# A change to a kernel

A Trainium2 kernel in raw Bass. Each change is traced through the code before it is run; then its result is given, and at the end why.

## The inputs

From the reference program:

~~~python
kernel_name = 'mk_decoder_postln_d1_seqx_r8_2ddfc9'
~~~

The reference program's inputs, by name, type and shape:

~~~text
x: float32 [16, 128, 256]
ctx_2048: float32 [16, 128, 256]
mask_Bx1xSxS_fk0: float32 [16, 1, 128, 128]
L0_attn_Wqkv: float32 [768, 256]
L0_attn_bqkv: float32 [768]
L0_attn_Wo: float32 [256, 256]
L0_attn_bo: float32 [256]
L0_xattn_Wq: float32 [256, 256]
L0_xattn_Wk: float32 [256, 256]
L0_xattn_Wv: float32 [256, 256]
L0_xattn_Wo: float32 [256, 256]
L0_xattn_gate: float32 [1, 32, 1, 1]
L0_ffn_wq: float32 [256, 2048]
L0_ffn_bq: float32 [2048]
L0_ffn_wk: float32 [256, 2048]
L0_ffn_bk: float32 [2048]
L0_ffn_wv: float32 [256, 2048]
L0_ffn_bv: float32 [2048]
L0_ffn_wo: float32 [2048, 256]
L0_ffn_bo: float32 [256]
L0_ffn_ln1_w: float32 [256]
L0_ffn_ln1_b: float32 [256]
L0_ffn_ln2_w: float32 [256]
L0_ffn_ln2_b: float32 [256]
L0_ffn_w_gate: float32 [256, 4]
L0_ffn_we1: float32 [4, 256, 256]
L0_ffn_be1: float32 [4, 256]
L0_ffn_we2: float32 [4, 256, 256]
L0_ffn_be2: float32 [4, 256]
~~~

## The kernel

This version passes the check below. Parts that the changes do not touch are left out, as marked.

~~~python
from contextlib import ExitStack
import numpy as np
import concourse.bass as bass
from concourse import mybir
F32 = mybir.dt.float32
F32R = mybir.dt.float32r
BF16 = mybir.dt.bfloat16
ALU = mybir.AluOpType
ACT = mybir.ActivationFunctionType
AX = mybir.AxisListType
EPS = 1e-5
VIA = {False: lambda t, i: False, True: lambda t, i: False}
FMAX = 3.4028234663852886e38
NB, S, D = 16, 128, 256
PAIRS_Q = [0, 0, 0, 1, 1, 2]
PAIRS_K = [0, 1, 2, 0, 1, 0]
class Lane:
    def __init__(self):
        self.todo, self.cur, self.rest = [], None, 0
    def busy(self):
        return self.cur is not None or len(self.todo) > 0
    def tick(self, force=False):
        self.rest -= 1
        if self.rest > 0 and not force:
            return
        while self.cur is not None or self.todo:
            if self.cur is None:
                self.cur = self.todo.pop(0)()
            r = next(self.cur, 0)
            if r:
                self.rest = r
                return
            self.cur = None
class Prog:
    def __init__(self, nc, ctx):
        self.nc, self.ctx = nc, ctx
        self.q = {e: [] for e in ("pe", "dve", "act", "pool", "sp")}
        self.sems, self.count, self.seen = {}, {}, {}
    def sem(self, name):
        if name not in self.sems:
            self.sems[name] = self.ctx.enter_context(self.nc.semaphore(name))
            self.count[name] = 0
        return self.sems[name]
    def wait(self, eng, toks):
        for t in toks:
            if t is None:
                continue
            name, v = t
            if self.seen.get((eng, name), 0) < v:
                self.seen[(eng, name)] = v
                s = self.sem(name)
                self.q[eng].append(lambda e, s=s, v=v: e.wait_ge(s, v))
    def op(self, eng, fn, waits=(), inc=None, by=1):
        self.wait(eng, waits)
        if inc is None:
            self.q[eng].append(fn)
            return None
        s = self.sem(inc)
        self.count[inc] += by
        self.q[eng].append(lambda e: fn(e).then_inc(s, by))
        return (inc, self.count[inc])
    def dma(self, out, in_, waits, inc, eng="sp"):
        return self.op(eng, lambda e: e.dma_start(out, in_), waits, inc, 16)
    def emit(self):
        with self.nc.Block() as block:
            def run(name):
                def body(e):
                    for f in self.q[name]:
                        f(e)
                return body
            block.sync(run("sp"))
            block.gpsimd(run("pool"))
            block.scalar(run("act"))
            block.vector(run("dve"))
            block.tensor(run("pe"))
def mm3(P, out, lh, ll, rh, rl, waits, start, stop, inc=None, skip=False):
    tok = None
    for n, (a, b) in enumerate(((lh, rh), (lh, rl), (ll, rh))):
        tok = P.op("pe", lambda e, a=a, b=b, n=n: e.matmul(
            out, a, b, start=start and n == 0, stop=stop and n == 2, skip_group_check=skip),
            waits if n == 0 else (), inc if n == 2 else None)
    return tok
def program(nc, I, out, phases=4, nchunks=8):
    ctx = ExitStack()
    P = Prog(nc, ctx)
    def sb(name, shape, dt=F32, st=ctx):
        return st.enter_context(nc.sbuf_tensor(name, shape, dt))
    bank = [ctx.enter_context(nc.psum_tensor(f"bank{k}", [128, 512], F32)) for k in range(8)]
    free = [() for _ in range(8)]
    X = sb("X", [128, NB, D])
# ... lines 91 to 97 left out
    ve = sb("ve", [128, 8])
    rstd = sb("rstd", [128, 8])
    loads = [P.dma(ident[:, :], I["c_ident"], (), "ld_c"),
             P.dma(causal[:, :], I["c_causal"], (), "ld_c"),
             P.dma(causalT[:, :], I["c_causalT"], (), "ld_c")]
    t_c = loads[-1]
    xv = I["x"].rearrange("b p d -> p b d")
    t_x = [P.dma(X[:, 2 * c:2 * c + 2, :], xv[:, 2 * c:2 * c + 2, :], (), f"ld_x{c}") for c in range(8)]
    t_idb = P.op("dve", lambda e: e.tensor_copy(identb[:, :], ident[:, :]), [t_c], "k_dve")
    t_half = P.op("dve", lambda e: e.memset(mhalf[:, :], -0.5), (), "k_dve")
    xdone = {b: (t_x[b // 2],) for b in range(NB)}
    ln_n = [0]
    ln_free = [() for _ in range(8)]
    z_free = [()]
    def layernorm(src, srcw, dst, dstw, name):
        k = ln_n[0] % 8
        ln_n[0] += 1
        t = P.op("dve", lambda e: e.bn_stats(stat[:, k, :], src), [*srcw, *ln_free[k]], "ln_dve")
        t = P.op("dve", lambda e: e.bn_aggr(mv[:, k, :], stat[:, k, :]), [t], "ln_dve")
        t = P.op("dve", lambda e: e.tensor_scalar(ve[:, k:k + 1], mv[:, k, 1:2], EPS, None, ALU.add), [t], "ln_dve")
        t = P.op("pool", lambda e: e.tensor_tensor(rstd[:, k:k + 1], ve[:, k:k + 1], mhalf[:, 0:1], ALU.pow),
                 [t, t_half], "ln_pool")
        def last():
            t2 = P.op("dve", lambda e: e.tensor_scalar(dst, src, mv[:, k, 0:1], rstd[:, k:k + 1],
                                                       ALU.subtract, ALU.mult), [t, *dstw], name)
            ln_free[k] = (t2,)
            return t2
        return last
    st_ab = ExitStack()
    STK = sb("stk", [128, 320, 128], BF16, st_ab)
    VPOOL = sb("vpool", [128, 256, 32], F32, st_ab)
    XTh_ = [sb(f"XTh{i}", [128, 2, 256], F32R, st_ab) for i in range(2)]
    XTl_ = [sb(f"XTl{i}", [128, 2, 256], F32R, st_ab) for i in range(2)]
    ab = sb("ab", [128, 2, 256], F32, st_ab)
    tt = sb("tt", [128, 4, 256], F32, st_ab)
    y = sb("y", [128, 2, 256], F32, st_ab)
    z = sb("z", [128, D], F32, st_ab)
    PB = [sb(f"PB{i}", [128, 3, 2, 256], BF16, st_ab) for i in range(2)]
    PT = [sb(f"PT{i}", [128, 512], F32, st_ab) for i in range(3)]
    R = sb("R", [128, 256], F32, st_ab)
    ON = sb("ON", [128, 256], F32, st_ab)
    OS = sb("OS", [128, 256], F32, st_ab)
    OTh = sb("OTh", [128, 256], F32R, st_ab)
    OTl = sb("OTl", [128, 256], F32R, st_ab)
    sc = {"ab": (), "pb": [(), ()], "npb": 0, "y": (), "tt": (), "bank7": False, "ab_held": False}
    xt_free = [(), ()]
    pt_free = [() for _ in range(3)]
    smallf = {"R": (), "ON": (), "OT": (), "XB": ()}
    ahead_lane, split_lane, end_lane, shift_lane, init_lane = Lane(), Lane(), Lane(), Lane(), Lane()
    lanes = (ahead_lane, split_lane, end_lane, shift_lane, init_lane)
    xnext = {}
    pv_done = {}
    B_STACK = [(i + 3) % 5 for i in range(5)]
    B_VP = [("s", 0, 160), ("a", 0, 192), ("s", 1, 224), ("a", 1, 128), ("s", 2, 96), ("a", 2, 0), ("s", 3, 32), ("a", 3, 64)]
    def drain(which):
        while any(l.busy() for l in which):
            for l in which:
                l.tick(True)
    def small_layer(L, nd, nh, adapter, st):
        nI = nh // 8
        w = 32 // nI
        half = nd // 2
        NQ = 32 if adapter else 16
        KR = 128 if adapter else 99
        KS_ = 128 if adapter else 96
        kinds = ("s", "a") if adapter else ("s",)
        U = (2 if adapter else 1) * 2 * nI
        UU = 2 * nI
        NBUF = 5 if adapter else 10
        NVP = 4 if adapter else 10
        CH = 2
        NCH = nchunks
        nkt = 3 if adapter else 2
        tens = ("q", "k", "a")[:nkt]
        def s_(n, shape, dt=F32):
            return sb(L + "_" + n, shape, dt, st)
        Wh = s_("Wh", [128, 2, 1024], F32R)
        Wl = s_("Wl", [128, 2, 1024], F32R)
        if adapter:
            tabs = s_("tabs", [128, 3, 128])
        else:
            tabs = VPOOL[:, 224:248, :].rearrange("p (t a) b -> p t (a b)", t=6)
        if adapter:
            QS = [STK[:, 64 * j:64 * j + 32, :] for j in B_STACK]
            KS = [STK[:, 64 * j + 32:64 * j + 48, :] for j in B_STACK]
            AS = [STK[:, 64 * j + 48:64 * j + 64, :] for j in B_STACK]
            VP = {k: [None] * NVP for k in kinds}
            for k, i, o in B_VP:
                VP[k][i] = VPOOL[:, o:o + 32, :]
            Wst = [VPOOL[:, 160 + 32 * n:192 + 32 * n, :].rearrange("p a b -> p (a b)") for n in range(2)]
        else:
            QS = [STK[:, 32 * i:32 * i + 16, :] for i in range(NBUF)]
            KS = [STK[:, 32 * i + 16:32 * i + 32, :] for i in range(NBUF)]
            VP = {"s": [VPOOL[:, 16 * i:16 * i + 16, :] for i in range(NVP)]}
            AS = None
# ... lines 193 to 200 left out
        if adapter:
            CX = s_("CX", [128, 2, 256])
            MK = [s_(f"MK{i}", [128, 2, 128]) for i in range(2)]
            MT = [s_(f"MT{i}", [128, 2, 128]) for i in range(2)]
# ... lines 205 to 209 left out
        RW = {k: 3 * nd + (6 if adapter and k == "q" else 0) for k in tens}
        DR = {k: [nc.dram_tensor(f"{L}dr{k}{i}", [2, RW[k] * nh * 128], BF16, kind="Internal").ap()
                  for i in range(2)] for k in tens}
        DS = [nc.dram_tensor(f"{L}ds{i}", [len(kinds), 3 * nh, 128], BF16, kind="Internal").ap() for i in range(2)]
# ... lines 214 to 223 left out
        def split_weights():
            for n in range(2):
                ns = slice(n * 1024, n * 1024 + 1024)
                twh = P.op("act", lambda e, n=n, ns=ns: e.activation(Whf[:, ns], Wst[n], ACT.Copy), [tw], "w_act")
                twl = P.op("dve", lambda e, n=n, ns=ns: e.tensor_tensor(Wlf[:, ns], Wst[n], Whf[:, ns].bitcast(F32), ALU.subtract),
                           [twh], "w_dve")
            wtok[:] = [twh, twl]
            if adapter:
                wtok.append(P.op("act", lambda e: e.activation(tg[:, :], gt[:, :], ACT.Tanh), [tw_g], "w_act"))
# ... lines 233 to 252 left out
        def from_a(bufs):
            out_ = []
            for p in bufs:
                last = [b for b in range(2 * nchunks) if b % 10 == p]
                if last:
                    if ("A", "s", last[-1]) not in pv_done:
                        return None
                    out_.append(pv_done[("A", "s", last[-1])])
            return out_ + [wtok_a[1]]
        def init_stack(i):
            p = 2 * B_STACK[i]
            while from_a((p, p + 1)) is None:
                yield 1
            fr = from_a((p, p + 1))
            ts = [P.op("pool", lambda e, T=T: e.memset(T, 0.0), fr, "z_pool") for T in (QS[i], KS[i], AS[i])]
            yield 1
            for T, r in ((KS, 48), (AS, 51)):
                for g in (0, 64):
                    t_ones[i] = P.dma(T[i][g + r:g + r + 3, :, :], ot[0:3, :], [ts[-1]], f"ld_o{i}")
            for k in tens:
                stack_free[(k, i)] = (ts[-1],)
        def init_vp(k, i, o):
            bufs = (o // 16, o // 16 + 1) if o < 160 else ()
            while from_a(bufs) is None or (o == 224 and ("A", 2 * nchunks - 1) not in xnext):
                yield 1
            more = (*a_last["bo"], *a_last["tabs"]) if o == 224 else ()
            vp_free[(k, i)] = (P.op("pool", lambda e: e.memset(VP[k][i], 0.0), [wtok[1], *more, *from_a(bufs)], "z_pool"),)
            yield 1
# ... lines 281 to 284 left out
        def dr_sem(k, i):
            if not adapter:
                return f"dr_{k}{i}"
            p = 2 * B_STACK[i]
            return {"q": f"dr_q{p}", "k": f"dr_k{p}", "a": f"dr_q{p + 1}"}[k]
        st_ready = {}
        cx_free = [()]
        mk_free = [() for _ in range(2)]
        mask_used = {}
        v_ready, m_ready, mt_ready, c_ready = {}, {}, {}, {}
        def load_small(c):
            i = c % 2
            c_ready[c] = P.dma(CX[:, :, :], I["ctx"].rearrange("b p d -> p b d")[:, 2 * c:2 * c + 2, :],
                               cx_free[0], "ld_cx")
        def load_mask(c):
            i = c % 2
            m_ready[c] = P.dma(MK[i][:, :, :], I["mask"].rearrange("b o p k -> p (b o) k")[:, 2 * c:2 * c + 2, :],
                               mk_free[i], f"ld_mk{i}")
        def pieces(c):
            out_ = []
            i2 = c % 2
            g = 6
            xt, xt_last, t_mk = {}, {}, {}
            def transpose_in(n):
                for b in range(2):
                    src = CX[:, b, :] if n else X[:, 2 * c + b, :]
                    sw = (c_ready[c],) if n else xdone[2 * c + b]
                    for t in range(2):
                        tk = P.op("pe", lambda e, t=t, src=src, b=b: e.transpose(
                            bank[g][:, t * 256 + b * 128:t * 256 + b * 128 + 128], src[:, t * 128:t * 128 + 128], ident[:, :]),
                            [*sw, *free[g], t_c], "xt_pe" if (b, t) == (1, 1) else None)
                if n:
                    cx_free[0] = (tk,)
                    if c + 1 < NCH:
                        load_small(c + 1)
                gh = XTh[n][:, :, :].rearrange("p a b -> p (a b)")
                gl = XTl[n][:, :, :].rearrange("p a b -> p (a b)")
                yield 1
                t1 = P.op("act", lambda e: e.activation(gh, bank[g][:, :], ACT.Copy), [tk, *xt_free[n]], "xt_act")
                yield 1
                t2 = P.op("dve", lambda e: e.tensor_tensor(gl, bank[g][:, :], gh.bitcast(F32), ALU.subtract),
                          [t1, *xt_free[n]], "xt_dve")
                free[g] = (t2,)
                xt[n] = (t1, t2)
                yield 1
            def masks():
                while c >= 2 and c - 2 not in mask_used:
                    yield 1
                for b in range(2):
                    tk = P.op("pe", lambda e, b=b: e.transpose(bank[g][:, b * 128:b * 128 + 128], MK[i2][:, b, :], ident[:, :]),
                              [t_mk[0], *free[g], t_c], "mt_pe" if b else None)
                yield 1
                t1 = P.op("act", lambda e: e.activation(MT[i2][:, :, :].rearrange("p a b -> p (a b)"), bank[g][:, 0:256], ACT.Copy),
                          [tk, *mask_used.get(c - 2, ())], "mt_act")
                free[g] = (t1,)
                mt_ready[c] = (t1, t_mk[0])
            def clamp():
                mkf = MK[i2][:, :, :].rearrange("p a b -> p (a b)")
                t_mk[0] = P.op("dve", lambda e: e.tensor_scalar(mkf, mkf, -FMAX, None, ALU.max), [m_ready[c]], "mk_dve")
                yield 1
            def project(ti):
                k = tens[ti]
                n = 1 if ti == 2 else 0
                col0 = 0 if ti == 0 else 256
                for hf in range(2):
                    for t in range(2):
                        cs = slice(col0 + hf * 128, col0 + hf * 128 + 128)
                        tk = mm3(P, bank[g][:, hf * 256:hf * 256 + 256], Wh[:, t, cs], Wl[:, t, cs],
                                 XTh[n][:, t, :], XTl[n][:, t, :], [*wtok, *xt[n], *free[g]],
                                 t == 0, t == 1, "pj_pe" if (hf, t) == (1, 1) else None)
                    yield 1
                while sc["ab_held"]:
                    yield 1
                sc["ab_held"] = True
                tev = []
                for hf in range(2):
                    if adapter:
                        f = lambda e, hf=hf: e.activation(ab[:, hf, :], bank[g][:, hf * 256:hf * 256 + 256], ACT.Copy,
                                                          scale=1.0 if ti else float(1.0 / np.sqrt(8.0)))
                    else:
                        f = lambda e, hf=hf: e.activation(ab[:, hf, :], bank[g][:, hf * 256:hf * 256 + 256], ACT.Identity,
                                                          bias=bcol[:, 2 * ti + hf:2 * ti + hf + 1])
                    tev.append(P.op("act", f, [tk, *sc["ab"]] + ([] if adapter else [tw_b]), "ab_act"))
                free[g] = (tev[-1],)
                split_lane.todo.append(lambda: split(ti, k, tev[1]))
                yield 2
            def split(ti, k, te):
                pb = sc["npb"] % 2
                sc["npb"] += 1
                if ti == 2:
                    src, e2 = ab, te
                else:
                    src = y
                    v3 = lambda a: a.rearrange("p (b s) -> p b s", b=2)
                    tc = 0 if ti == 0 or adapter else 3
                    v4 = lambda a: a.rearrange("p f (b s) -> p (f b) s", b=2)
                    cosb = tabs[:, tc, :].unsqueeze(1).to_broadcast([128, 4, 128])
                    for hf in range(2):
                        sinb = tabs[:, tc + 1 + hf, :].unsqueeze(1).to_broadcast([128, 2, 128])
                        p1 = P.op("pool", lambda e, hf=hf, sinb=sinb: e.tensor_tensor(
                            v3(tt[:, hf, :]), v3(ab[:, 1 - hf, :]), sinb, ALU.mult), [te, *sc["tt"], tw_t], "rp_pool")
                    d1 = P.op("dve", lambda e: e.tensor_tensor(v4(tt[:, 2:4, :]), v4(ab[:, :, :]), cosb, ALU.mult),
                              [te, *sc["tt"], tw_t], "rp_dve")
                    sc["ab"] = (p1, d1)
                    if not adapter:
                        a_last["tabs"] = (p1, d1)
                    sc["ab_held"] = False
                    e2 = P.op("pool", lambda e: e.tensor_tensor(y[:, :, :], tt[:, 2:4, :], tt[:, 0:2, :], ALU.add),
                              [d1, p1, *sc["y"]], "rp_pool")
                    sc["tt"] = (e2,)
                    yield 2
                h1 = P.op("act", lambda e: e.activation(PB[pb][:, 0, :, :], src[:, :, :], ACT.Copy),
                          [e2, *sc["pb"][pb]], "sp_act")
                h2 = P.op("pool", lambda e: e.tensor_tensor(y[:, :, :], src[:, :, :], PB[pb][:, 0, :, :], ALU.subtract),
                          [h1, *sc["y"]], "sp_pool")
                if ti == 2:
                    sc["ab"] = (h2,)
                    sc["ab_held"] = False
                yield 2
                h3 = P.op("act", lambda e: e.activation(PB[pb][:, 1, :, :], y[:, :, :], ACT.Copy), [h2], "sp_act")
                h4 = P.op("pool", lambda e: e.tensor_tensor(PB[pb][:, 2, :, :], y[:, :, :], PB[pb][:, 1, :, :], ALU.subtract),
                          [h3], "sp_pool")
                sc["y"] = (h4,)
                yield 1
                dr = DR[k][i2]
                wv = dr[:, 0:3 * nd * nh * 128].rearrange("b (a p t) -> b p a t", a=6, p=128)
                for b in range(2):
                    twr = P.dma(wv[b], PB[pb][:, :, :, b * 128:b * 128 + 128].rearrange("p a f t -> p (a f) t"),
                                [h4], f"dw_{k}{i2}")
                sc["pb"][pb] = (twr,)
                yield 2
                rows = dr.rearrange("b (r c) -> b r c", c=nh * 128)
                for b in range(2):
                    i3 = (2 * c + b) % NBUF
                    while (k, i3) not in stack_free:
                        yield 1
                    fr = stack_free.pop((k, i3))
                    T = {"q": QS, "k": KS, "a": AS}[k][i3]
# ... lines 423 to 436 left out
            def values(n, b):
                k = kinds[n]
                bi = (2 * c + b) % NVP
                while (k, bi) not in vp_free:
                    yield 1
                fr = vp_free.pop((k, bi))
                for t in range(2):
                    xs = slice(b * 128, b * 128 + 128)
                    tk = mm3(P, bank[g][:, 0:256], XTh[n][:, t, xs], XTl[n][:, t, xs], Wh[:, t, 512:768], Wl[:, t, 512:768],
                             [*xt[n], *wtok, *free[g]], t == 0, t == 1, "v_pe" if t else None)
                if b:
                    xt_free[n] = (tk,)
                yield 1
                vv = VP[k][bi][:, :, :].rearrange("p (g i) x -> p g i x", i=nI)
                src = bank[g][:, 0:256].rearrange("p (g i x) -> p g i x", i=nI, x=nd)
                for i in range(nI):
                    t1 = P.op("act", lambda e, i=i: e.activation(vv[:, :, i, w * i:w * i + w], src[:, :, i, :], ACT.Copy),
                              [tk, *fr], "v_act")
                free[g] = (t1,)
                v_ready[(k, 2 * c + b)] = t1
                yield 2
            if adapter:
                out_ += [lambda: transpose_in(1)]
            out_ += [lambda: transpose_in(0), lambda: project(0), lambda: project(1)]
            if adapter:
                out_ += [lambda: project(2), clamp, masks]
            for n in range(nkt - 1):
                for b in range(2):
                    out_.append(lambda n=n, b=b: values(n, b))
            return out_
        s_red, pv_last, shift_ready, o_done = {}, {}, {}, {}
        nmf = [(), ()]
        nmT_free = [(), ()]
        nmb_free = [()]
        def unit_of(u):
            b, r = divmod(u, U)
            kd, r = divmod(r, UU)
            t, i = divmod(r, nI)
            return b, kd, t, i, [(nh // 2) * t + nI * j + i for j in range(4)]
        def kst(kd):
            return (KS, AS)[kd] if adapter else KS
        def max_unit(u):
            b, kd, t, i, hs = unit_of(u)
            c, bb = divmod(b, 2)
            i3 = b % NBUF
            ts = slice(0, 128)
            kb = u % 2
            wt = [st_ready[("q", b)], st_ready[("a" if kd else "k", b)], t_ones[i3], *free[kb]]
            for j, h in enumerate(hs):
                tk = P.op("pe", lambda e, j=j, h=h: e.matmul(
                    bank[kb][:, j * 128:j * 128 + 128], QS[i3][0:KS_, h, ts], kst(kd)[i3][0:KS_, h % 16, ts],
                    start=True, stop=True), wt, "s_pe" if j == 3 else None)
            while nmf[b % 2] is None:
                shift_lane.tick(True)
            m = nm[b % 2]
            dst = m[:, kd, t, i, :]
            if kd == 0:
                mk = MK[c % 2][:, bb, :] if adapter else causal[:, :]
                mw = mt_ready[c] if adapter else (t_c,)
                for j in range(4):
                    sl = bank[kb][:, j * 128:j * 128 + 128]
                    tr = P.op("dve", lambda e, j=j, sl=sl: e.tensor_tensor_reduce(
                        out=sl, in0=sl, in1=mk, scale=-1.0, scalar=FMAX, op0=ALU.add, op1=ALU.min,
                        accum_out=dst[:, j:j + 1]), [tk, *mw, *nmf[b % 2]], "m_dve" if j == 3 else None)
            else:
                tr = P.op("dve", lambda e: e.tensor_reduce(dst, bank[kb][:, :].rearrange("p (a b) -> p a b", a=4),
                                                           AX.X, ALU.max, negate=True), [tk, *nmf[b % 2]], "m_dve")
            free[kb] = (tr,)
            if b % 2 == 1 and u % U == UU - 1:
                mk_free[c % 2] = (tr,)
            if u % U == U - 1:
                nmf[b % 2] = None
                shift_lane.todo.append(lambda: shift(b, tr))
        def shift(b, tr):
            c, bb = divmod(b, 2)
            i3 = b % NBUF
            nk = len(kinds)
            W_ = nk * nh
            src = nm[b % 2][:, :, :, :, :]
            t1 = None
            for kd in range(nk):
                for t in range(2):
                    o = t * (nh // 2)
                    t1 = P.op("dve", lambda e, kd=kd, t=t, o=o: e.tensor_copy(
                        nr[:, kd, o:o + nh // 2].rearrange("p (j i) -> p i j", j=4), src[:, kd, t, :, :]),
                        [tr, *nmb_free[0]], "sh_dve")
            nmf[b % 2] = (t1,)
            t2 = P.op("dve", lambda e: e.tensor_copy(nmb[:, :, 0, :], nr[:, :, :]), [t1, *nmb_free[0]], "sh_dve")
            t3 = P.op("dve", lambda e: e.tensor_tensor(nb[:, :, :], nr[:, :, :], nmb[:, :, 0, :], ALU.subtract), [t2], "sh_dve")
            t4 = P.op("dve", lambda e: e.tensor_copy(nmb[:, :, 1, :], nb[:, :, :]), [t3], "sh_dve")
            t5 = P.op("dve", lambda e: e.tensor_tensor(nmb[:, :, 2, :], nb[:, :, :], nmb[:, :, 1, :], ALU.subtract), [t4], "sh_dve")
            yield 2
            while sc["bank7"]:
                yield 1
            sc["bank7"] = True
            g = 7
            gv = bank[g][:, :].bitcast(BF16)
            for kd in range(nk):
                tk = P.op("pe", lambda e, kd=kd: e.transpose(gv[0:3 * nh, kd * 128:kd * 128 + 128],
                                                             nmb[:, kd, :, :].rearrange("p a b -> p (a b)"), identb[:, :]),
                          [t5, t_idb, *free[g]], "sh_pe" if kd == nk - 1 else None)
            nmb_free[0] = (tk,)
            yield 1
            nT = nmT[b % 2]
            ta = P.op("act", lambda e: e.activation(nT[:, :, :].rearrange("p a b -> p (a b)"), gv[0:3 * nh, 0:nk * 128], ACT.Copy),
                      [tk, *nmT_free[b % 2]], "sh_act")
            free[g] = (ta,)
            sc["bank7"] = False
            ds = DS[b % 2]
            td = P.dma(ds.rearrange("k p t -> p k t"), nT[:, :, :], [ta], f"ds{L}{b % 2}")
            nmT_free[b % 2] = (td,)
            yield 1
            dv = ds.rearrange("k (p h) t -> (k p) h t", p=3)
            for hg in range(2 if adapter else 1):
                row = 64 * hg + 48 if adapter else 96
                td = P.dma(QS[i3][row:row + 3 * nk, 16 * hg:16 * hg + 16, :], dv[:, 16 * hg:16 * hg + 16, :], [td],
                           f"dsh{L}{b % 2}")
            shift_ready[b] = td
        def via_pool(t, i):
            return VIA[adapter](t, i)
        def main_unit(u):
            b, kd, t, i, hs = unit_of(u)
            c, bb = divmod(b, 2)
            i3 = b % NBUF
            ts = slice(0, 128)
            kb = 2 + u % 2
            for j, h in enumerate(hs):
                tk = P.op("pe", lambda e, j=j, h=h: e.matmul(
                    bank[kb][:, j * 128:j * 128 + 128], kst(kd)[i3][0:KR, h % 16, ts], QS[i3][0:KR, h, ts],
                    start=True, stop=True), [shift_ready[b], t_ones[i3], *free[kb]], "t_pe" if j == 3 else None)
            pi = u % 3
            if kd == 0:
                mk = (MT[c % 2][:, bb, :] if adapter else causalT[:, :]).unsqueeze(1).to_broadcast([128, 4, 128])
                v4 = lambda a: a.rearrange("p (a b) -> p a b", a=4)
                mw = mt_ready[c] if adapter else (t_c,)
                if via_pool(t, i):
                    tm = P.op("act", lambda e: e.activation(PT[pi][:, :], bank[kb][:, :], ACT.Copy), [tk, *pt_free[pi]], "mt_act")
                    free[kb] = (tm,)
                    tm = P.op("pool", lambda e: e.tensor_tensor(v4(PT[pi][:, :]), v4(PT[pi][:, :]), mk, ALU.add),
                              [tm, *mw], "mt_pool")
                    return pi, tm
                tm = P.op("dve", lambda e: e.tensor_tensor(v4(PT[pi][:, :]), v4(bank[kb][:, :]), mk, ALU.add),
                          [tk, *pt_free[pi], *mw], "mt_dve")
                free[kb] = (tm,)
                te = P.op("act", lambda e: e.activation(PT[pi][:, :], PT[pi][:, :], ACT.Exp), [tm], "e_act")
            else:
                te = P.op("act", lambda e: e.activation(PT[pi][:, :], bank[kb][:, :], ACT.Exp), [tk, *pt_free[pi]], "e_act")
                free[kb] = (te,)
            return te
        def late_exp(pi, tm):
            return P.op("act", lambda e: e.activation(PT[pi][:, :], PT[pi][:, :], ACT.Exp), [tm], "e_act")
        def pv_unit(u, te):
            b, kd, t, i, hs = unit_of(u)
            ob = 4 + (b * len(kinds) + kd) % 2
            k = kinds[kd]
            bi = b % NVP
            first = (t, i) == (0, 0)
            last = (t, i) == (1, nI - 1)
            wt = [te, v_ready[(k, b)], t_one, *free[ob]]
            pi = u % 3
            for den in range(2):
                for j, h in enumerate(hs):
                    lw = ones[:, i, :] if den else VP[k][bi][:, h, :]
                    cs = den * 256 + t * 128
                    tk = P.op("pe", lambda e, j=j, lw=lw, cs=cs, den=den: e.matmul(
                        bank[ob][32 * j:32 * j + 32, cs:cs + 128], lw, PT[pi][:, j * 128:j * 128 + 128],
                        start=first and den == 0, stop=last and den == 1, skip_group_check=True),
                        wt, "pv_pe" if (den, j) == (1, 3) else None)
            pt_free[pi] = (tk,)
# ... lines 606 to 615 left out
        def normalise(b, kd, ob, tk):
# ... lines 617 to 620 left out
                          [tk, *smallf["R"]], "n_dve")
                yield 1
            if adapter and kd:
                for t in range(2):
                    sl = slice(t * 128, t * 128 + 128)
                    t2 = P.op("dve", lambda e, t=t, sl=sl: e.scalar_tensor_tensor(
                        out=ON[:, sl], in0=bank[ob][:, sl], scalar=tg[:, t:t + 1], in1=R[:, sl],
                        op0=ALU.mult, op1=ALU.mult), [t1, wtok[2], *smallf["ON"]], "n_dve")
            else:
                t2 = P.op("dve", lambda e: e.tensor_tensor(dst[:, :], bank[ob][:, 0:256], R[:, :], ALU.mult),
                          [t1, *smallf["ON"], *smallf["XB"]], "n_dve")
            free[ob] = (t2,)
            smallf["R"] = (t2,)
            if adapter and kd == 0:
                yield 1
                return
            if adapter:
                t2 = P.op("pool", lambda e: e.tensor_tensor(ON[:, :], ON[:, :], OS[:, :], ALU.add), [t2], "n_pool")
                yield 1
                t3 = P.op("act", lambda e: e.activation(OTh[:, :], ON[:, :], ACT.Copy), [t2, *smallf["OT"]], "n_act")
                t4 = P.op("pool", lambda e: e.tensor_tensor(OTl[:, :], ON[:, :], OTh[:, :].bitcast(F32), ALU.subtract),
                          [t3, *smallf["OT"]], "n_pool")
            else:
                for t in range(2):
                    sl = slice(t * 128, t * 128 + 128)
                    t3 = P.op("act", lambda e, t=t, sl=sl: e.activation(OTh[:, sl], ON[:, sl], ACT.Identity,
                                                                        bias=bcol[:, 4 + t:5 + t]),
                              [t2, *smallf["OT"]], "n_act")
                for t in range(2):
                    sl = slice(t * 128, t * 128 + 128)
                    t4 = P.op("dve", lambda e, t=t, sl=sl: e.scalar_tensor_tensor(
                        out=OTl[:, sl], in0=ON[:, sl], scalar=bcol[:, 4 + t:5 + t], in1=OTh[:, sl].bitcast(F32),
                        op0=ALU.add, op1=ALU.subtract), [t3, *smallf["OT"]], "n_dve")
            smallf["ON"] = (t3, t4)
            if adapter:
                resid = X[:, b, :]
                rw = xdone[b]
            else:
                resid = OS[:, :]
                rw = (P.op("pool", lambda e: e.tensor_tensor(OS[:, :], X[:, b, :], bo, ALU.add),
                           [*xdone[b], tw_bo, *smallf["XB"]], "xb_pool"),)
                a_last["bo"] = rw
            yield 5 if adapter else 5
            toks = (t3, t4)
            while sc["bank7"]:
                yield 1
            sc["bank7"] = True
            g = 7
            for t in range(2):
                sl = slice(t * 128, t * 128 + 128)
                tk = mm3(P, bank[g][:, 0:256], OTh[:, sl], OTl[:, sl], Wh[:, t, 768:1024], Wl[:, t, 768:1024],
                         [*toks, *free[g]], t == 0, t == 1, "wo_pe" if t else None)
            smallf["OT"] = (tk,)
            yield 1
            tz_ = P.op("dve", lambda e: e.tensor_tensor(z[:, :], bank[g][:, 0:256], resid, ALU.add),
                       [tk, *rw, *z_free[0]], "z_dve")
            free[g] = (tz_,)
            sc["bank7"] = False
            smallf["XB"] = (tz_,)
            fin = layernorm(z[:, :], (tz_,), X[:, b, :], (), "ln_dve")
            yield 1
            tx = fin()
            z_free[0] = (tx,)
            xdone[b] = (tx,)
            xnext[(L, b)] = True
            if adapter:
                saved[b] = P.dma(x2d[b], X[:, b, :], [tx], f"sv{b // 4}")
        NU = NCH * 2 * U
        LAG = U + (12 if adapter else 8)
        ahead = 1 if adapter else 2
        if adapter:
            load_small(0)
            for c in range(min(2, NCH)):
                load_mask(c)
        else:
            for c in range(min(ahead, NCH)):
                ahead_lane.todo += pieces(c)
            drain(lanes)
        delay = 6 if adapter else 0
        pend = {}
        def force():
            for l in lanes:
                l.tick(True)
        def step(s):
            r = s % (2 * U)
            if s < NU and r == delay and s // (2 * U) + ahead < NCH:
                ahead_lane.todo += pieces(s // (2 * U) + ahead)
            if s < NU:
                b, kd = s // U, s % U // UU
                while ("q", b) not in st_ready or ("ak"[kd == 0], b) not in st_ready or (adapter and b // 2 not in mt_ready):
                    force()
                max_unit(s)
            shift_lane.tick()
            end_lane.tick()
            ahead_lane.tick()
            split_lane.tick()
            v = s - LAG
            if 0 <= v < NU:
                while v // U not in shift_ready:
                    shift_lane.tick(True)
                    end_lane.tick(True)
                pend[v] = main_unit(v)
            if isinstance(pend.get(v - 1, ("",))[0], int):
                pend[v - 1] = late_exp(*pend[v - 1])
            end_lane.tick()
            ahead_lane.tick()
            split_lane.tick()
            if 0 <= v - 2 < NU:
                b, kd = (v - 2) // U, (v - 2) % U // UU
                while (kinds[kd], b) not in v_ready or free[4 + (b * len(kinds) + kd) % 2] is None:
                    force()
                pv_unit(v - 2, pend.pop(v - 2))
            shift_lane.tick()
# ... lines 734 to 739 left out
            if adapter and s < NU:
                if r == 0 and 2 <= c < NCH:
                    load_mask(c)
        return dict(step=step, n=NU, steps=NU + LAG + 3, pieces=pieces, split_weights=split_weights, wtok=wtok,
                    init=init_q if adapter else None)
    x2d = nc.dram_tensor("x2", [NB, 128, 256], F32, kind="Internal").ap()
    saved = {}
    layer_free, wtok_a, a_last = [], [], {}
    LA = small_layer("A", 16, 16, False, st_ab)
    wtok_a.extend(LA["wtok"])
    LB = small_layer("B", 8, 32, True, st_ab) if phases >= 2 else None
# ... lines 751 to 792 left out
    def norm(b):
        fins[b] = layernorm(src[:, c * n + b, :], xdone[c * n + b], XN[:, b, :], xn_free[b], "xn_dve")
    def norm2(b):
        tn[b] = fins[b]()
# ... lines 797 to 820 left out
def big_attention(P, nc, I, st, st2, sb, bank, free, X, xdone, ident, causal, t_c, layernorm, layer_free, x2d, saved, nb):
    L = "C"
    enter = tuple(layer_free)
    def s_(n, shape, dt=F32):
        return sb(L + "_" + n, shape, dt, st)
    def k_(n, shape, dt=F32):
        return sb(L + "_" + n, shape, dt, st2)
    W = 2048
    Wh = [k_(f"Wh{i}", [128, W], F32R) for i in range(2)]
    Wl = [k_(f"Wl{i}", [128, W], F32R) for i in range(2)]
    XN = k_("XN", [128, 4, 256])
    XF = k_("XF", [128, 2, 512])
# ... lines 833 to 843 left out
    QK = [s_(f"QK{i}", [128, 2, 512]) for i in range(3)]
    V = [s_(f"V{i}", [128, 4, 256]) for i in range(2)]
    Pt = [s_(f"P{i}", [128, 512]) for i in range(2)]
    PT = s_("PT", [128, 512])
# ... lines 848 to 861 left out
    def load_half(src, n, dst, sem, waits):
        return P.dma(dst, src[:, n * 1024:n * 1024 + 1024], waits, sem)
    def split_half(i, n, src, waits):
        ns = slice(n * 1024, n * 1024 + 1024)
        a = P.op("act", lambda e: e.activation(Wh[i][:, ns], src, ACT.Copy), waits, "w_act")
        b = P.op("dve", lambda e: e.tensor_tensor(Wl[i][:, ns], src, Wh[i][:, ns].bitcast(F32), ALU.subtract), [a], "w_dve")
        wt.setdefault(i, ())
        wt[i] += (a, b)
        return b
    gs = [0]
    def gb():
        gs[0] ^= 1
        g = 6 + gs[0]
        def fr(t=None):
            if t is None:
                return free[g]
            free[g] = (t,)
        return g, fr
# ... lines 880 to 892 left out
    def prepare(c):
        return normed_transposed(P, L, c, 4, X, xdone, wcol, t_w, XN, xn_free, XF, XTh[0], XTl[0],
                                 lambda: (*xt_free[0], *xf_free[0]), bank, gb, ident, t_c, layernorm)
# ... lines 896 to 937 left out
    def scores(u):
        qi, kb, qk = u % 2, u % 2, u % 3
        for b in range(4):
            bs = slice(b * 128, b * 128 + 128)
            tk = P.op("pe", lambda e, bs=bs: e.matmul(bank[kb][:, bs], QK[qk][:, 0, bs], QK[qk][:, 1, bs],
                                                      start=True, stop=True),
                      [ready[(u, 0)], ready[(u, 1)], *free[kb]], "s_pe" if b == 3 else None)
        qk_free[qk] = (tk,)
        for b in range(4):
            sl = bank[kb][:, b * 128:b * 128 + 128]
            tr = P.op("dve", lambda e, b=b, sl=sl: e.tensor_tensor_reduce(
                out=sl, in0=sl, in1=causal[:, :], scale=-1.0, scalar=FMAX, op0=ALU.add, op1=ALU.min,
                accum_out=nm[qi][:, b:b + 1]), [tk, *nmf[qi]], "m_dve" if b == 3 else None)
        return tr
    def exps(u, tr):
        qi = kb = u % 2
        for b in range(4):
            bs = slice(b * 128, b * 128 + 128)
            te = P.op("act", lambda e, b=b, bs=bs: e.activation(Pt[qi][:, bs], bank[kb][:, bs], ACT.Exp, scale=-1.0,
                                                                bias=nm[qi][:, b:b + 1], accum_out=sm[qi][:, b:b + 1]),
                      [tr, *p_free[qi], *smf[qi]], "e_act" if b == 3 else None)
        free[kb] = (te,)
        nmf[qi] = (te,)
        return te
    def soft(u, te):
        qi = u % 2
        td = P.op("dve", lambda e: e.reciprocal(rc[qi][:, :], sm[qi][:, :]), [te, *smf[qi]], "r_dve")
        tp = P.op("pool", lambda e: e.tensor_tensor(
            Pt[qi][:, :].rearrange("p (a b) -> p a b", a=4), Pt[qi][:, :].rearrange("p (a b) -> p a b", a=4),
            rc[qi][:, :].unsqueeze(2).to_broadcast([128, 4, 128]), ALU.mult), [td], "r_pool")
        smf[qi] = (tp,)
        return tp
    def turn(u, tp):
        qi = u % 2
        for b in range(4):
            bs = slice(b * 128, b * 128 + 128)
            tk = P.op("pe", lambda e, bs=bs: e.transpose(bank[2][:, bs], Pt[qi][:, bs], ident[:, :]),
                      [tp, t_c, *free[2]], "t_pe" if b == 3 else None)
        p_free[qi] = (tk,)
        ta = P.op("act", lambda e: e.activation(PT[:, :], bank[2][:, :], ACT.Copy), [tk, *pt_free[0]], "pt_act")
        free[2] = (ta,)
        return ta
    def pv(u, c, ta):
        hp, hh = divmod(u % 16, 2)
        h = 2 * hp + hh
        for b in range(4):
            bs = slice(b * 128, b * 128 + 128)
            tk = P.op("pe", lambda e, b=b, bs=bs: e.matmul(bank[3][:, bs], V[hp % 2][:, b, hh * 128:hh * 128 + 128],
                                                           PT[:, bs], start=True, stop=True),
                      [ta, ready[("v", c, hp, 0)], ready[("v", c, hp, 1)], *free[3]], "pv_pe" if b == 3 else None)
        pt_free[0] = (tk,)
# ... lines 989 to 997 left out
    def outp(u, toks):
        hp, hh = divmod(u % 16, 2)
        cs = slice(1536 + hh * 256, 1536 + hh * 256 + 256)
        for b in range(4):
            yb = 4 + b // 2
            bs = slice(b * 128, b * 128 + 128)
            for n, (x_, w_) in enumerate(((OTh, Wh), (OTh, Wl), (OTl, Wh))):
                tk = P.op("pe", lambda e, b=b, n=n, x_=x_, w_=w_, yb=yb, bs=bs: e.matmul(
                    bank[yb][:, (b % 2) * 256:(b % 2) * 256 + 256], x_[:, bs], w_[hp][:, cs],
                    start=(u % 16 == 0 and b % 2 == 0 and n == 0), stop=(u % 16 == 15 and b % 2 == 1 and n == 2),
                    skip_group_check=True), [*toks, *wt[hp], *free[yb]], "y_pe" if (b, n) == (3, 2) else None)
        ot_free[0] = (tk,)
        return tk
    def residual(c, tk):
        for b in range(4):
            yb = 4 + b // 2
            bi = 4 * c + b
            t1 = P.op("dve", lambda e, b=b, yb=yb, bi=bi: e.tensor_tensor(
                X[:, bi, :], bank[yb][:, (b % 2) * 256:(b % 2) * 256 + 256], X[:, bi, :], ALU.add),
                [tk, *xdone[bi], saved[bi]], "x_dve")
            free[yb] = (t1,)
            t2 = P.op("pool", lambda e, bi=bi: e.tensor_tensor(X[:, bi, :], X[:, bi, :], bo[:, :], ALU.add),
                      [t1, t_bo], "x_pool")
            xdone[bi] = (t2,)
# ... lines 1022 to 1031 left out
    NU = 16 * nch
    te, tp, ta, to, w_last = {}, {}, {}, {}, {}
# ... lines 1034 to 1042 left out
    for u in range(NU + 3):
# ... lines 1044 to 1074 left out
        if c + 1 < nch:
# ... lines 1076 to 1079 left out
            if r == 13:
                xt_free[0] = (tlast,)
                while steps:
                    steps.pop(0)()
        elif c + 1 == nch:
# ... lines 1085 to 1102 left out
            if r == 13:
                xt_free[0] = (tlast,)
                while dsteps:
                    dsteps.pop(0)()
    layer_free.clear()
    layer_free.extend([tk, *xdone[nb - 1], *[t for k in range(8) for t in free[k]]])
    return dict(Wh=Wh[:2], Wl=Wl[:2], XN=XN, XF=XF, XTh=XTh[0], XTl=XTl[0], wcol=wcol2, t_w=t_w2, xt=dxt, wt=(*wt[0], *wt[1]))
def experts(P, nc, I, st, sb, bank, free, X, xdone, ident, causal, t_c, layernorm, layer_free, x2d, saved, nb, ov, kept):
    L = "D"
    enter = tuple(layer_free)
    def s_(n, shape, dt=F32):
        return sb(L + "_" + n, shape, dt, st)
# ... lines 1115 to 1119 left out
    XN = kept["XN"]
    XF = [kept["XF"], s_("XF1", [128, 2, 512])]
    XTh = [kept["XTh"], s_("XTh1", [128, 2, 512], F32R)]
    XTl = [kept["XTl"], s_("XTl1", [128, 2, 512], F32R)]
    G = [s_(f"G{i}", [128, 512]) for i in range(2)]
    HH = [s_(f"HH{i}", [128, 8, 512], F32R) for i in range(2)]
    HL = [s_(f"HL{i}", [128, 8, 512], F32R) for i in range(2)]
# ... lines 1127 to 1147 left out
    def gb():
        gs[0] = (gs[0] + 1) % 4
        g = 4 + gs[0]
        def fr(t=None):
            if t is None:
                return free[g]
            free[g] = (t,)
        return g, fr
# ... lines 1156 to 1164 left out
    def load_x2(c):
        x2t[c] = P.dma(X2[c % 2][:, :, :], x2d[4 * c:4 * c + 4].rearrange("b p d -> p b d"),
                       [*[saved[4 * c + b] for b in range(4)], *x2_free[c % 2]], f"ld_x2{c % 2}")
    def prepare(c):
        return normed_transposed(P, L, c, 4, X, xdone, wcol, t_w, XN, xn_free, XF[c % 2], XTh[c % 2], XTl[c % 2],
                                 lambda: xt_free[c % 2], bank, gb, ident, t_c, layernorm)
    def gate(c, xt):
# ... lines 1172 to 1178 left out
        D_ = lambda fn, w: P.op("dve", fn, w, "g_dve")
# ... lines 1180 to 1210 left out
        e_, it = divmod(m, 2)
# ... lines 1212 to 1224 left out
    def combine(c, b, hd, tcomb):
# ... lines 1226 to 1229 left out
        for e_ in range(4):
            kb = e_
            for it in range(2):
                m = e_ * 2 + it
                cs = slice(m * 256, m * 256 + 256)
                tk = mm3(P, bank[kb][:, 0:256], HH[i][:, m, bs], HL[i][:, m, bs], W2h[:, cs], W2l[:, cs],
                         [*hd[m], *wt, *free[kb]], it == 0, it == 1, "o_pe" if it else None)
            t1 = P.op("dve", lambda e, e_=e_, kb=kb: e.tensor_tensor(tb[e_ % 2][:, :], bank[kb][:, 0:256], b2[:, e_, :], ALU.add),
                      [tk, t_b2, *yf[yi]] + ([] if e_ < 2 else [tprev[e_ % 2]]), "o_dve")
            free[kb] = (t1,)
            in1 = X2[i][:, b, :] if e_ == 0 else y[yi][:, :]
            t2 = P.op("dve", lambda e, e_=e_, in1=in1: e.scalar_tensor_tensor(
# ... lines 1242 to 1247 left out
        def last():
            t = fin()
            yf[yi] = (t,)
            P.dma(ov[:, bi, :], X[:, bi, :], [t], "st_o")
# ... lines 1252 to 1288 left out
def tables():
# ... lines 1290 to 1295 left out
    def tab(theta, pos, nh, scale):
        ang = (pos[None, :] * theta[:, None]).astype(f)
        ang = np.repeat(ang, nh, axis=0)
        co, si = np.cos(ang), np.sin(ang)
        sc = f(scale)
        return np.stack([co * sc, -si * sc, si * sc, co, -si, si], axis=1).astype(f)
    bf = mybir.dt.np(BF16)
    c["c_zero"] = np.zeros((6, 4096), bf)
# ... lines 1304 to 1311 left out
    si[64:] *= -1
    sc = f(1.0 / np.sqrt(128.0))
    c["Ctabs"] = np.stack([co * sc, si * sc, co, si], axis=1).astype(f)
    return c
def rows_ktile(w):
    return np.ascontiguousarray(w.reshape(2, 128, -1).transpose(1, 0, 2).reshape(128, -1))
def halves(nd, nh):
    return np.array([h * nd + f * (nd // 2) + d for f in range(2) for d in range(nd // 2) for h in range(nh)])
def layouts(a):
    f = {}
    pA, pB = halves(16, 16), halves(8, 32)
    W = np.asarray(a["L0_attn_Wqkv"]).T
# ... lines 1324 to 1354 left out
def kernel(**inputs):
    import concourse.bacc as bacc
    from concourse.bass_utils import run_bass_kernel_spmd as run
    nc = bacc.Bacc("TRN2", target_bir_lowering=False, num_devices=1)
    arrays = {**tables(), **layouts(inputs)}
    I = {k: nc.dram_tensor("in_" + k, v.shape, mybir.dt.from_np(v.dtype), kind="ExternalInput").ap()
         for k, v in arrays.items()}
    out = nc.dram_tensor("out_0", (NB, S, D), F32, kind="ExternalOutput").ap()
    program(nc, I, out)
    r = run(nc, [{"in_" + k: v for k, v in arrays.items()}], core_ids=[0])
    return r.results[0]["out_0"]
~~~

## The check

Each version is built for the chip and then run in the instruction-level simulator with its race detector on. The run must end, and the outputs must be finite and agree with the reference within bounds. A version can fail by a data race, a semaphore race, a deadlock, NaN or inf, wrong values, a read of memory that it has not written, or a refusal by the build. The simulator fills memory that was never written with NaN and refuses most reads of bytes that still belong to an earlier tile.

## Change 1, to the kernel above

~~~diff
--- before.py
+++ after.py
@@ -9,6 +9,7 @@
 ACT = mybir.ActivationFunctionType
 AX = mybir.AxisListType
 EPS = 1e-5
+M1, M2 = 2, 2
 VIA = {False: lambda t, i: False, True: lambda t, i: False}
 FMAX = 3.4028234663852886e38
 NB, S, D = 16, 128, 256
@@ -139,7 +140,7 @@
     OS = sb("OS", [128, 256], F32, st_ab)
     OTh = sb("OTh", [128, 256], F32R, st_ab)
     OTl = sb("OTl", [128, 256], F32R, st_ab)
-    sc = {"ab": (), "pb": [(), ()], "npb": 0, "y": (), "tt": (), "bank7": False, "ab_held": False}
+    sc = {"ab": (), "pb": [(), ()], "npb": 0, "y": (), "tt": (), "max_bank": 1, "ab_held": False}
     xt_free = [(), ()]
     pt_free = [() for _ in range(3)]
     smallf = {"R": (), "ON": (), "OT": (), "XB": ()}
@@ -326,7 +327,7 @@
                           [t1, *xt_free[n]], "xt_dve")
                 free[g] = (t2,)
                 xt[n] = (t1, t2)
-                yield 1
+                yield M2
             def masks():
                 while c >= 2 and c - 2 not in mask_used:
                     yield 1
@@ -338,6 +339,7 @@
                           [tk, *mask_used.get(c - 2, ())], "mt_act")
                 free[g] = (t1,)
                 mt_ready[c] = (t1, t_mk[0])
+                yield M1
             def clamp():
                 mkf = MK[i2][:, :, :].rearrange("p a b -> p (a b)")
                 t_mk[0] = P.op("dve", lambda e: e.tensor_scalar(mkf, mkf, -FMAX, None, ALU.max), [m_ready[c]], "mk_dve")
@@ -481,6 +483,7 @@
             i3 = b % NBUF
             ts = slice(0, 128)
             kb = u % 2
+            sc["max_bank"] = kb
             wt = [st_ready[("q", b)], st_ready[("a" if kd else "k", b)], t_ones[i3], *free[kb]]
             for j, h in enumerate(hs):
                 tk = P.op("pe", lambda e, j=j, h=h: e.matmul(
@@ -526,22 +529,17 @@
             t4 = P.op("dve", lambda e: e.tensor_copy(nmb[:, :, 1, :], nb[:, :, :]), [t3], "sh_dve")
             t5 = P.op("dve", lambda e: e.tensor_tensor(nmb[:, :, 2, :], nb[:, :, :], nmb[:, :, 1, :], ALU.subtract), [t4], "sh_dve")
             yield 2
-            while sc["bank7"]:
-                yield 1
-            sc["bank7"] = True
-            g = 7
+            g = sc["max_bank"] ^ 1
             gv = bank[g][:, :].bitcast(BF16)
             for kd in range(nk):
                 tk = P.op("pe", lambda e, kd=kd: e.transpose(gv[0:3 * nh, kd * 128:kd * 128 + 128],
                                                              nmb[:, kd, :, :].rearrange("p a b -> p (a b)"), identb[:, :]),
                           [t5, t_idb, *free[g]], "sh_pe" if kd == nk - 1 else None)
             nmb_free[0] = (tk,)
-            yield 1
             nT = nmT[b % 2]
             ta = P.op("act", lambda e: e.activation(nT[:, :, :].rearrange("p a b -> p (a b)"), gv[0:3 * nh, 0:nk * 128], ACT.Copy),
                       [tk, *nmT_free[b % 2]], "sh_act")
             free[g] = (ta,)
-            sc["bank7"] = False
             ds = DS[b % 2]
             td = P.dma(ds.rearrange("k p t -> p k t"), nT[:, :, :], [ta], f"ds{L}{b % 2}")
             nmT_free[b % 2] = (td,)
@@ -550,7 +548,7 @@
             for hg in range(2 if adapter else 1):
                 row = 64 * hg + 48 if adapter else 96
                 td = P.dma(QS[i3][row:row + 3 * nk, 16 * hg:16 * hg + 16, :], dv[:, 16 * hg:16 * hg + 16, :], [td],
-                           f"dsh{L}{b % 2}")
+                           f"dsh{L}{b % (2 if adapter else 4)}")
             shift_ready[b] = td
         def via_pool(t, i):
             return VIA[adapter](t, i)
@@ -662,9 +660,6 @@
                 a_last["bo"] = rw
             yield 5 if adapter else 5
             toks = (t3, t4)
-            while sc["bank7"]:
-                yield 1
-            sc["bank7"] = True
             g = 7
             for t in range(2):
                 sl = slice(t * 128, t * 128 + 128)
@@ -675,7 +670,6 @@
             tz_ = P.op("dve", lambda e: e.tensor_tensor(z[:, :], bank[g][:, 0:256], resid, ALU.add),
                        [tk, *rw, *z_free[0]], "z_dve")
             free[g] = (tz_,)
-            sc["bank7"] = False
             smallf["XB"] = (tz_,)
             fin = layernorm(z[:, :], (tz_,), X[:, b, :], (), "ln_dve")
             yield 1
@@ -686,7 +680,7 @@
             if adapter:
                 saved[b] = P.dma(x2d[b], X[:, b, :], [tx], f"sv{b // 4}")
         NU = NCH * 2 * U
-        LAG = U + (12 if adapter else 8)
+        LAG = U + (9 if adapter else 8)
         ahead = 1 if adapter else 2
         if adapter:
             load_small(0)
~~~

### Trace

1. The hunks, in the order of the diff.
   - `M1, M2 = 2, 2` adds two pacing constants.
   - The `sc` entry `"bank7"` becomes `"max_bank": 1`.
   - The last yield of `transpose_in` becomes `yield M2`, and `masks` gains `yield M1`.
   - `max_unit` records `sc["max_bank"] = kb`.
   - `shift` moves from bank 7 to bank `max_bank ^ 1`, and loses the bank-7 loop and the `yield 1` between its transposes and the copy `ta`.
   - `dsh` is indexed `b % 4` in layer A and stays `b % 2` in layer B.
   - `normalise` loses its bank-7 flag.
   - `LAG` in layer B goes from 28 to 25 (U is 16).

2. Names. `M1` and `M2` are module constants, defined before use. `sc["max_bank"]` exists from the start. Every printed use of `sc["bank7"]` is removed; the unprinted lines are not guessed at.

3. Pacing. Could `yield M2` let a DR write overtake its readers? Layer A has U = 4, so a chunk takes 8 steps.
   - For chunk 2, with pieces queued at step 0, the order is: transposes, `xt_dve`, the `project(0)` matmuls, the `ab` copies, `h1`, `h3`.
   - Just before `h3`, the ACT queue receives the `ab` copies of `project(1)`. These wait for PE matmuls placed behind `max_unit(0)`, which waits for `st_ready[("q", 0)]`. The DR write therefore follows the reads of b = 0, and likely those of b = 1.
   - `yield M1` comes after `mt_ready[c]` is set, so it only delays the next piece.

4. The new bank in `shift`. Could the transposes overwrite scores still being read?
   - At step 12, `max_unit(12)` uses bank 0, so g = 1. `free[1]` is the `tr` of unit 11, the last DVE access there. The transposes wait for `*free[g]`.
   - `ta` reads bank 1 and `free[g] = (ta,)` is set with no yield in between. `max_unit(13)` then waits for `ta`.
   - When `max_unit` itself ticks the lane, `max_bank` is already its own kb, so the other bank is chosen. In the tail the same tokens hold.
   - Initially `max_bank` is 1, giving bank 0. The first shift is queued only at step 3, when bank 1 is current, so g = 0 with unit 2's token.

5. PSUM rules. The transposes write bf16 into 48 partitions (layer A) or 96 (layer B), in at most 512 bytes of the bank. The Trainium skill's PSUM page says a 1- or 2-byte transpose overwrites, and that `first_mm` clears the bits of the bank. Later score matmuls have `start=True`, so they overwrite. The bitcast view is the one already used on bank 7.

6. Bank 7 without its flag. In the printed small layers only `normalise` still uses it. It holds the bank across one yield, before `free[g] = (tz_,)`. A `Lane` runs one generator at a time and `shift` no longer enters the bank, so removing the flag exposes no second printed user there.

7. Deadlock. Every new token names an operation emitted earlier. PE transposes wait for earlier DVE work; `ta` waits for earlier PE work and an earlier DMA. Emission order is a valid execution order, so no cycle forms.

8. `LAG` in layer B. `shift(b)` is queued at step 16b + 15 and `main_unit` for b starts at 16b + 25. If the shift is late, `while v // U not in shift_ready` ticks it. `shift(b + 2)` is queued at 16b + 47, long after PE has waited for `shift_ready[b]`. Layer B's two `DS` and `dsh` slots therefore remain ordered.

9. The removed yield in layer A. `LAG` is 12. `shift(0)` is queued at step 3 and `shift(2)` at step 11.
   - The first tick of step 11 runs the DVE part and gives rest = 2. The second leaves 1. The first tick of step 12 reaches 0 and resumes.
   - Before the change, that tick emitted the transposes and yielded. `main_unit(0)` then emitted its PE wait for `shift_ready[0]`, its DVE add and its ACT `Exp`. The second tick emitted `ta`, behind that `Exp` on the ACT queue. The write of `DS[0]` for b = 2 thus followed completion of the b = 0 `dsh` read.
   - After the change, transposes, `ta` and `P.dma(ds.rearrange("k p t -> p k t"), ...)` all leave in the first tick, before `main_unit(0)`.

10. Does anything else order that write after the read?
    - `ta` waits for `tk` and `nmT_free[0]`. The latter is the earlier `ds` write, not the `dsh` read.
    - The DVE work before `t5` includes main units only of earlier batches; for b = 2 there are none.
    - The DMA itself waits only for `[ta]`. The printed SP waits contain none on `dshA0`.
    - Both DMAs are issued from SP. The skill's DMA page says nothing orders DMAs across the 16 engines, and that only the completion semaphore gives order. The read has outer dimension 3 and the write 48, so on its rule they use 3 and 16 engines.

11. The same pattern in the middle: `shift(8)` is queued at step 35 and writes `DS[0]` in the first tick of step 36, before `main_unit(24)` waits for `shift_ready[6]`. At the end, `shift(15)` is queued at step 63 and resumes at step 64, before `main_unit(52)` waits for b = 13. The pattern recurs.

12. The semaphore. With `b % 4`, b = 0 and b = 4 share `dshA0`. `ta` for b = 4 leaves at step 20, behind `Exp` operations of main units 0 to 7, so PE's wait at 16 precedes the second increment. That closes the counter, but `DS` still has two slots.

13. Weighing. Bank reuse is closed by `free[g]`, and the counter by four semaphores. The open place is likely `DS[b % 2]` in layer A: the write for b + 2 and the read for b have no wait between them on the read's own semaphore. In time they are several steps apart, so values would likely survive; a checker that accepts SP queue order would be silent. The forecast is a data race on DRAM, held with moderate confidence.

Verdict before the run: it fails with a data race (chance of passing: 45 in 100).

### Result

The version passed the check.

## Why change 1 passed

A near version failed with a semaphore race:

~~~text
SemaphoreRace: SP (I-171) increments semaphore 156:dshA0 from 16 to 32 and is not ordered after PE (I-10972)'s wait for it >= 16, which can be met by SP (I-143) (incremented it to 16) and also by this update: on hardware the wait may pass after either.
~~~

From that version to this one:

~~~diff
--- before.py
+++ after.py
@@ -549,5 +549,5 @@
                 row = 64 * hg + 48 if adapter else 96
                 td = P.dma(QS[i3][row:row + 3 * nk, 16 * hg:16 * hg + 16, :], dv[:, 16 * hg:16 * hg + 16, :], [td],
-                           f"dsh{L}{b % 2}")
+                           f"dsh{L}{b % (2 if adapter else 4)}")
             shift_ready[b] = td
         def via_pool(t, i):
@@ -681,5 +681,5 @@
                 saved[b] = P.dma(x2d[b], X[:, b, :], [tx], f"sv{b // 4}")
         NU = NCH * 2 * U
-        LAG = U + (8 if adapter else 8)
+        LAG = U + (9 if adapter else 8)
         ahead = 1 if adapter else 2
         if adapter:
~~~

The place nearest to breaking is layer A's `dsh` counter. U is 4 and `LAG` 12. `shift(2)` is queued at step 11; with the bank-7 loop and `yield 1` gone, the first tick of step 12 emits its transposes, `ta` and the `ds` write before `main_unit(0)` puts the PE wait on `shift_ready[0]`. The second tick emits the `dsh` DMA.

Under `b % 2` that DMA would take `dshA0` from 16 to 32 with neither PE's wait for 16 nor the update which that wait counted in its chain. The near version's message states this pair: two SP updates can meet one PE wait. The rule comes from the message. In the kernel before change 1, `yield 1` placed `ta` behind the `Exp` of unit 0 on ACT, which needs the matmuls after that wait.

With `b % (2 if adapter else 4)`, b = 2 uses `dshA2`. The next update of `dshA0`, for b = 4, has its `ta` at step 20, behind `Exp` operations that follow the wait. Layer B keeps two counters: its unit for b starts at 16b + 25, well before `shift(b + 2)` is queued at 16b + 47.

Bank reuse is held by `*free[g]`, with `free[g] = (ta,)` set before any yield.

The trace in hindsight. Step 13 went wrong. Step 10 found no wait on `dshA0`, and step 12 had closed the counter correctly, but step 13 turned "no wait between them" for `DS[b % 2]` into a forecast of a reported race while conceding that a checker accepting SP queue order "would be silent". That was assumed, not derived: `dsh` for b = 0 and the `ds` write for b = 2 are both SP DMAs, issued in that order, the second several steps later. Within one ring of one DMA engine the later write comes after the earlier read; across engines the completion semaphore gives the order, and SP's wait for the `ds` write of b = 1, a 16-engine DMA issued after that `dsh`, stands between the two. No message says how the checker placed these two.

The pass does not settle the order of these two on a chip (not run).

Step 4 also errs. The shift queued at step 3 resumes at step 4, when `sc["max_bank"] = kb` has set 0, so g is 1 with unit 3's token, not 0 with unit 2's. `*free[g]` covers either case.

To carry over. When a removed yield moves the operations that a later batch's DMA waits for ahead of an earlier batch's wait, recount which batches share that DMA's semaphore. Judge a missing wait between two DMAs of one queue separately for the checker and for the chip.
